# A change to a kernel

A Trainium2 kernel in raw Bass. Each change is traced through the code before it is run; then its result is given, and at the end why.

## The inputs

From the reference program:

~~~python
kernel_name = 'mk_adj_preln_d4_adj_r2_0ffb12'
~~~

The reference program's inputs, by name, type and shape:

~~~text
x: float32 [8, 2048, 128]
adj: float32 [2048, 2048]
L0_gnn_W: float32 [128, 128]
L1_gnn_W: float32 [128, 128]
L1_gnn_a: float32 [256, 1]
L2_gnn_Wg0: float32 [128, 128]
L2_gnn_bg0: float32 [128]
L2_gnn_Wg1: float32 [128, 128]
L2_gnn_bg1: float32 [128]
L2_gnn_Wih: float32 [4, 512, 128]
L2_gnn_Whh: float32 [4, 512, 128]
L2_gnn_bih: float32 [4, 512]
L2_gnn_bhh: float32 [4, 512]
L3_gnn_W1: float32 [256, 128]
L3_gnn_b1: float32 [256]
L3_gnn_g1: float32 [256]
L3_gnn_be1: float32 [256]
L3_gnn_W2: float32 [128, 256]
L3_gnn_b2: float32 [128]
L3_gnn_g2: float32 [128]
L3_gnn_be2: float32 [128]
~~~

## The kernel

This version passes the check below. Parts that the changes do not touch are left out, as marked.

~~~python
import concourse.bass as bass
from concourse import mybir
from contextlib import ExitStack
F32 = mybir.dt.float32
F32R = mybir.dt.float32r
U8 = mybir.dt.uint8
I32 = mybir.dt.int32
ALU = mybir.AluOpType
ACT = mybir.ActivationFunctionType
AX = mybir.AxisListType
P = 128
B, N, D = 8, 2048, 128
# ... lines 13 to 17 left out
SKIP = 4
HALF = T // 2
SPREAD = 40.0
class Tile:
# ... lines 22 to 36 left out
    def within(self, lo, hi):
        return self.i is not None or lo <= self.off < hi
def run_slots(eng, slot, n, head=2, tail=3):
    for t in range(head):
        slot(Tile(t))
    with eng.Fori(head // 2, (n - tail) // 2) as i:
# ... lines 43 to 58 left out
class Program:
# ... lines 60 to 73 left out
    def sems(self, name, n=2):
        return [self.sem(f"{name}{k}") for k in range(n)]
# ... lines 76 to 79 left out
class LayerNorm:
# ... lines 81 to 95 left out
    def vector(self, dve, t, x, later, part=None):
        lo, hi = part or (0, self.blocks)
        for b in range(lo, hi):
            last = dve.bn_stats(self.six[:, b], x[:, b])
        if hi < self.blocks:
# ... lines 101 to 108 left out
        if later:
# ... lines 110 to 115 left out
    def pool(self, pool, t, done, later):
        if later:
            pool.wait_ge(done, t)
        pool.wait_ge(self.measured, t + 1)
        pool.tensor_tensor(self.scale[:, :], self.var_eps[:, :], self.half[:, :], ALU.pow).then_inc(self.power, 1)
        pool.wait_ge(self.power, t + 1)
        pool.tensor_tensor(self.shift[:, :], self.minus_mean[:, :], self.scale[:, :],
                           ALU.mult).then_inc(self.scaled, 1)
    def scalar(self, act, t, x, out, done, part=None):
        lo, hi = part or (0, self.blocks)
        if lo == 0:
            act.wait_ge(self.scaled, t + 1)
        for b in range(lo, hi):
            last = act.activation(out[:, b], x[:, b], ACT.Relu, bias=self.shift[:, b:b + 1],
                                  scale=self.scale[:, b:b + 1])
        if hi == self.blocks:
            last.then_inc(done, 1)
def prepare(prog, io, keep, x, adj, a_col, wc_t):
# ... lines 134 to 136 left out
    with ExitStack() as ctx:
# ... lines 138 to 142 left out
        ln = LayerNorm(prog, ctx, "pln", B)
        x_in, h_out = prog.sems("px_in"), prog.sems("ph_out")
# ... lines 145 to 182 left out
        with ExitStack() as c2:
            stage = prog.sb(c2, "stage", [P, 2, T, P])
            at = prog.sb(c2, "at", [P, 2, T, P])
# ... lines 186 to 199 left out
            an_out = prog.sems("an_out")
            at_out = prog.sems("at_out")
            mask_out = prog.sems("mask_out")
# ... lines 203 to 207 left out
            def _(sp):
                def slot(t):
                    if t.within(0, T):
                        if t.within(2, T):
                            sp.wait_ge(ln_done, t.n - 1)
                            sp.dma_start(xt[:, t.par], x_tiles[t.n]).then_inc(x_in[t.par], 16)
                        sp.wait_ge(copied, t.n * 2 + 2)
                        sp.dma_start(io["adjT"][t.n], at[:, t.par]).then_inc(at_out[t.par], 16)
                        sp.wait_ge(normed, t.n + 1)
                        sp.dma_start(io["anorm"][t.n], an[:, t.par]).then_inc(an_out[t.par], 16)
                        sp.wait_ge(masked, t.n + 1)
                        sp.dma_start(io["mT"][t.n], mt[:, t.par]).then_inc(mask_out[t.par], 16)
                    if t.within(1, T + 1):
                        u = t - 1
                        sp.wait_ge(ln_done, u.n + 1)
                        sp.dma_start(io["h0"][u.n], ht[:, u.par]).then_inc(h_out[u.par], 16)
# ... lines 224 to 230 left out
            def _(act):
                def slot(t):
# ... lines 233 to 238 left out
                    if t.within(1, T + 1):
# ... lines 240 to 243 left out
                        for h in range(2):
                            act.wait_ge(turned, u.n * 2 + h + 1)
                            for c in range(HALF):
                                k = h * HALF + c
                                last = act.activation(at[:, u.par, k], pt[:, h, c], ACT.Copy,
                                                      accum_out=part[:, u.par, k:k + 1])
                            last.then_inc(copied, 1)
                    if t.within(2, T + 2):
# ... lines 252 to 254 left out
                        ln.scalar(act, u.n, xt[:, u.par], ht[:, u.par], ln_done)
# ... lines 256 to 259 left out
            def _(dve):
# ... lines 261 to 269 left out
                def slot(t):
                    if t.within(0, T):
                        dve.wait_ge(copied, t.n * 2 + 2)
                        if t.within(2, T):
                            dve.wait_ge(an_out[t.par], t.pair * 16)
                        dve.tensor_tensor(an[:, t.par], at[:, t.par], a_sb[:, :, bass.ts(t.n, P)],
                                          ALU.add).then_inc(added, 1)
                        dve.wait_ge(added, t.n + 1)
                        dve.tensor_scalar(an[:, t.par], an[:, t.par], 0.5, 0.0, ALU.mult,
                                          ALU.max).then_inc(normed, 1)
                        if t.within(2, T):
                            dve.wait_ge(mask_out[t.par], t.pair * 16)
                        dve.tensor_scalar(mt[:, t.par], at[:, t.par], 0.0, None, ALU.not_equal).then_inc(masked, 1)
                        if t.within(1, T):
                            dve.wait_ge(totalled, t.n * 3)
                        dve.wait_ge(normed, t.n + 1)
                        dve.tensor_reduce(small[:, 0], an[:, t.par], AX.X, ALU.add).then_inc(totalled, 1)
                        dve.tensor_tensor(col, col, part[:, t.par], ALU.add).then_inc(totalled, 1)
                        dve.wait_ge(totalled, t.n * 3 + 2)
                        dve.tensor_tensor(sym, sym, small[:, 0], ALU.add).then_inc(totalled, 1)
                        dve.wait_ge(x_in[t.par], t.pair * 16 + 16)
                        ln.vector(dve, t.n, xt[:, t.par], t.within(1, T))
# ... lines 292 to 305 left out
                dve.tensor_tensor(keep["deg3"][:, :], deg, dia, ALU.subtract).then_inc(ready, 1)
# ... lines 307 to 311 left out
            def _(pool):
                pool.memset(keep["halves"][:, :], -0.5).then_inc(powered, 1)
                pool.wait_ge(powered, 1)
                ln.pool_setup(pool)
                run_slots(pool, lambda t: ln.pool(pool, t.n, ln_done, t.within(1, T)), T, 2, 2)
# ... lines 317 to 320 left out
                def slot(t):
                    if t.within(0, T):
                        pe.wait_ge(staged, t.n + 1)
                        for h in range(2):
                            if t.within(1, T):
                                pe.wait_ge(copied, t.n * 2 + h - 1)
                            for c in range(HALF):
                                last = pe.transpose(pt[:, h, c], stage[:, t.par, h * HALF + c], ident[:, :])
                            last.then_inc(turned, 1)
# ... lines 330 to 332 left out
def product(prog, io, keep, name, adj_d, h_in, weights, kind, x_in_d=None):
# ... lines 334 to 337 left out
    with ExitStack() as ctx:
# ... lines 339 to 353 left out
        ln = LayerNorm(prog, ctx, n_("ln"), B) if uses_x else None
# ... lines 355 to 361 left out
        g_in = prog.sems(n_("g_in"), 4)
# ... lines 363 to 367 left out
        h_in_s = prog.sems(n_("h_in"))
        x_in_s = prog.sems(n_("x_in")) if uses_x else None
# ... lines 370 to 376 left out
        h_done = prog.sem(n_("h_done"))
        x_out = prog.sems(n_("x_out"))
# ... lines 379 to 397 left out
        def _(sp):
# ... lines 399 to 411 left out
            def slot(t):
# ... lines 413 to 423 left out
                if t.within(LAG, T + LAG):
# ... lines 425 to 428 left out
                    if kind in ("L0", "L2a"):
                        sp.wait_ge(h_done, u.n + 1)
                        sp.dma_start(io["h1" if kind == "L0" else "h2b"][u.n], hn[:, :, :]).then_inc(h_out, 16)
                    if kind == "L2b":
                        sp.wait_ge(h_done, u.n + 1)
# ... lines 434 to 438 left out
                if t.within(0, T):
                    if uses_x:
                        if t.within(2, T):
                            sp.wait_ge(x_out[t.par], t.pair * 16)
                            sp.wait_ge(h_done, t.n - 1)
# ... lines 444 to 450 left out
        def _(act):
# ... lines 452 to 462 left out
            def slot(t):
                if t.within(0, T - 1):
                    split(t + 1)
                if uses_x and t.within(LAG, T + LAG):
                    u = t - LAG
                    if u.within(1, T):
                        act.wait_ge(h_out, u.n * 16)
                        act.wait_ge(projected_s, u.n)
                    ln.scalar(act, u.n, xt[:, u.par], hn[:, :, :], h_done)
                if t.within(1, T + 1):
                    u = t - 1
                    act.wait_ge(turned, u.n + 1)
                    if u.within(1, T):
                        act.wait_ge(projected, u.n * halves)
                    act.activation(ut[:, :, :], pt[:, :, :], ACT.Copy).then_inc(ut_ready, 1)
            run_slots(act, slot, *slots)
        if uses_x:
            @block.gpsimd
            def _(pool):
                ln.pool_setup(pool)
                pool.tensor_tensor(keep["dinv3"][:, :], keep["deg3"][:, :], keep["halves"][:, :], ALU.pow)
                run_slots(pool, lambda t: ln.pool(pool, t.n, h_done, t.within(1, T)), T, 2, 2)
        @block.vector
        def _(dve):
            links = Chain(dve, own, {"L0": 4, "L2a": 1, "L2b": 1, "L3": 0}[kind])
            evac_link = Chain(dve, own2, 1)
            def split(t):
# ... lines 490 to 492 left out
                dve.tensor_tensor(a_lo[:, t.par], a_raw[:, :, :], a_hi[:, t.par].bitcast(F32),
                                  ALU.subtract).then_inc(a_low, 1)
            split(Tile(0))
            for s in range(T):
                dve.wait_ge(g_high, s + 1)
                h2 = ring[s % 4][:, :, :].rearrange("p b f -> p (b f)")
                if scale is None:
                    dve.tensor_tensor(g_lo[:, s], h2, g_hi[:, s].bitcast(F32), ALU.subtract).then_inc(g_low, 1)
                else:
                    dve.scalar_tensor_tensor(g_lo[:, s], h2, scale[:, s:s + 1], g_hi[:, s].bitcast(F32),
                                             ALU.mult, ALU.subtract).then_inc(g_low, 1)
# ... lines 504 to 522 left out
            def tail(u, part):
                if kind == "L0" and part == 1:
                    links.step(u.n)
                    dve.wait_ge(h_done, u.n + 1)
# ... lines 527 to 536 left out
                if kind == "L0":
# ... lines 538 to 542 left out
                    ln.vector(dve, u.n, xt[:, u.par], u.within(1, T))
                if kind in ("L2a", "L2b"):
# ... lines 545 to 554 left out
                    dve.tensor_scalar(hn[:, :, :], hn[:, :, :], 0.0, None, ALU.max).then_inc(h_done, 1)
# ... lines 556 to 565 left out
            def slot(t):
                if t.within(1, T + 1):
                    evacuate(t - 1)
                if kind == "L0" and t.within(LAG, T + LAG):
                    tail(t - LAG, 0)
                if t.within(0, T - 1):
                    split(t + 1)
                if t.within(LAG, T + LAG):
                    tail(t - LAG, 1 if kind == "L0" else 0)
            run_slots(dve, slot, *slots)
        @block.tensor
        def _(pe):
# ... lines 578 to 601 left out
            def project(u, k):
# ... lines 603 to 606 left out
                elif u.within(1, T):
                    pe.wait_ge(x_done if kind == "L0" else h_done, u.n)
# ... lines 609 to 616 left out
            def slot(t):
                pieces = [(0, 5), (5, 11), (11, T)]
                for j, (s0, s1) in enumerate(pieces):
                    if t.within(0, T):
                        main(t, s0, s1)
                    if t.within(1, T + 1):
                        if j == 0:
                            turn(t - 1)
                        elif j - 1 < halves:
                            project(t - 1, j - 1)
# ... lines 627 to 640 left out
def attention_ranges(prog, io, keep, weights, shared):
    nc = prog.nc
    bounds, factors = shared["bounds"], shared["factors"]
    with ExitStack() as ctx:
        ends = prog.sb(ctx, "g_ends", [P, 2, B])
# ... lines 646 to 684 left out
        def _(pe):
# ... lines 686 to 688 left out
            pe.transpose(ps[0:2 * B, 1, 0:P], ends[:, :, :].rearrange("p k b -> p (k b)"),
# ... lines 690 to 698 left out
        def _(dve):
            own = s["ends_own"]
            dve.tensor_reduce(ends[:, 0], s2[:, :, :], AX.X, ALU.max).then_inc(own, 1)
            dve.tensor_reduce(ends[:, 1], s2[:, :, :], AX.X, ALU.min).then_inc(own, 1)
            dve.wait_ge(own, 2)
            dve.tensor_scalar(ends[:, 1], ends[:, 1], -1.0, None, ALU.mult).then_inc(own, 1)
# ... lines 705 to 713 left out
            dve.tensor_tensor(dist[:, 1], s2[:, :, :], over(bounds[:, 0], T), ALU.subtract).then_inc(s["drawn"], 1)
            dve.wait_ge(s["drawn"], 2)
            dve.tensor_scalar(dist[:, 0], dist[:, 0], 0.0, ALPHA - 1.0, ALU.max, ALU.mult).then_inc(s["drawn"], 1)
            dve.tensor_tensor(bounds[:, 2], bounds[:, 0], bounds[:, 1], ALU.subtract).then_inc(s["known"], 1)
# ... lines 718 to 725 left out
def attention_near(prog, io, keep, shared):
# ... lines 727 to 736 left out
    with ExitStack() as ctx:
# ... lines 738 to 749 left out
        ln = LayerNorm(prog, ctx, "nln", T)
        ident = keep["ident"]
        sem, sems = (lambda s: prog.sem(f"n_{s}")), (lambda s: prog.sems(f"n_{s}"))
        ones_set, cols_set = sem("ones_set"), sem("cols_set")
        h_in, r_in = sems("h_in"), sems("r_in")
# ... lines 755 to 758 left out
        h_done, h_out = sem("h_done"), sem("h_out")
# ... lines 760 to 763 left out
        def _(sp):
            with sp.If(wide_flag(sp, shared) == 0):
# ... lines 766 to 773 left out
                def store(b):
                    sp.wait_ge(x_done, b.n * QUARTERS + QUARTERS)
                    sp.dma_start(batch_view(io["x2"])[b.n], xt[:, :, :]).then_inc(x_out, 16)
                    sp.wait_ge(h_done, b.n + 1)
                    sp.dma_start(batch_view(io["h2"])[b.n], hn[:, :, :]).then_inc(h_out, 16)
                inputs(Tile(0))
                def slot(b):
                    if b.within(0, B - 1):
                        inputs(b + 1)
                    if b.within(2, B + 1):
                        store(b - 2)
                    if b.within(1, B + 1):
                        if b.within(2, B + 1):
                            sp.wait_ge(x_out, b.n * 16 - 16)
                        sp.dma_start(xt[:, :, :], batch_view(io["x1"])[b.n - 1]).then_inc(x_in, 16)
# ... lines 789 to 793 left out
        def _(pool):
            with pool.If(wide_flag(pool, shared) == 0):
                ln.pool_setup(pool)
                pool.memset(hb[:, :, :, D:D + 1], 1.0).then_inc(ones_set, 1)
                run_slots(pool, lambda b: ln.pool(pool, b.n, h_done, b.within(1, B)), B, 2, 2)
        @block.scalar
        def _(act):
            with act.If(wide_flag(act, shared) == 0):
# ... lines 802 to 805 left out
                def normalise(b, blocks):
                    if blocks[0] == 0 and b.within(1, B):
                        act.wait_ge(h_out, b.n * 16)
                    ln.scalar(act, b.n, xt[:, :, :], hn[:, :, :], h_done, blocks)
# ... lines 810 to 817 left out
                def slot(b):
                    for j in range(T):
                        if b.within(0, B):
                            raise_over(b, j)
                        if b.within(1, B + 1) and j in COPY:
                            copy_turned(b - 1, COPY.index(j))
                        if b.within(1, B + 1) and j in NORMALISE:
                            normalise(b - 1, NORMALISE[j])
                batches(act, slot)
        @block.vector
        def _(dve):
            with dve.If(wide_flag(dve, shared) == 0):
# ... lines 830 to 866 left out
                def slot(b):
                    for j in range(T):
                        if b.within(0, B):
                            mask(b, j)
                        if b.within(1, B + 1) and j == DIVIDE:
                            divide(b - 1)
                        if b.within(1, B + 1) and j in ADD:
                            q = ADD.index(j)
                            add(b - 1, q)
                            dve.wait_ge(x_done, b.n * QUARTERS - QUARTERS + q + 1)
                            ln.vector(dve, b.n - 1, xt[:, :, :], b.within(2, B + 1), (QT * q, QT * q + QT))
                        if b.within(0, B - 1) and j == COLUMNS:
                            columns(b + 1)
                batches(dve, slot)
        @block.tensor
        def _(pe):
            with pe.If(wide_flag(pe, shared) == 0):
# ... lines 884 to 910 left out
                def slot(b):
                    for j in range(T):
                        if b.within(0, B):
                            accumulate(b, j)
                        if b.within(1, B + 1) and j in TURN:
                            turn(b - 1, TURN.index(j))
                        if b.within(1, B + 1) and j in PROJECT:
                            project(b - 1, PROJECT.index(j))
                batches(pe, slot)
def attention_wide(prog, io, keep, shared):
# ... lines 921 to 928 left out
    with ExitStack() as ctx:
# ... lines 930 to 942 left out
        low = prog.sb(ctx, "c_low", [P, 2])
# ... lines 944 to 948 left out
        ln = LayerNorm(prog, ctx, "cln", T)
        ident = keep["ident"]
        sem, sems = (lambda s: prog.sem(f"c_{s}")), (lambda s: prog.sems(f"c_{s}"))
        ones_set, mrow_set, adj_in = sem("ones_set"), sem("mrow_set"), sems("adj_in")
        h_in, row_in = sems("h_in"), sem("row_in")
        max_own, maxed = sem("max_own"), sem("maxed")
        r_turned, r_copied, r_out, r_in = sem("r_turned"), sem("r_copied"), sem("r_out"), sems("r_in")
# ... lines 956 to 959 left out
        h_done, h_out = sem("h_done"), sem("h_out")
# ... lines 961 to 964 left out
        def _(sp):
            with sp.If(wide_flag(sp, shared) == 1):
# ... lines 967 to 983 left out
                def store(b):
                    sp.wait_ge(h_done, b.n + 1)
# ... lines 986 to 989 left out
                def slot(b):
                    if b.within(0, B - 1):
                        inputs(b + 1)
                    if b.within(2, B + 1):
                        store(b - 2)
                    if b.within(1, B + 1):
                        if b.within(2, B + 1):
                            sp.wait_ge(x_out, b.n * 16 - 16)
                        sp.dma_start(xt[:, :, :], batch_view(io["x1"])[b.n - 1]).then_inc(x_in, 16)
                    if b.within(0, B - 1):
                        spread_rows(b + 1)
# ... lines 1001 to 1005 left out
        def _(pool):
            with pool.If(wide_flag(pool, shared) == 1):
                ln.pool_setup(pool)
                pool.memset(hb[:, :, :, D:D + 1], 1.0).then_inc(ones_set, 1)
                run_slots(pool, lambda b: ln.pool(pool, b.n, h_done, b.within(1, B)), B, 2, 2)
        @block.scalar
        def _(act):
            with act.If(wide_flag(act, shared) == 1):
# ... lines 1014 to 1024 left out
                def normalise(b, blocks):
                    if blocks[0] == 0 and b.within(1, B):
                        act.wait_ge(h_out, b.n * 16)
                    ln.scalar(act, b.n, xt[:, :, :], hn[:, :, :], h_done, blocks)
                copy_rows(Tile(0))
                def slot(b):
                    for j in range(T):
                        if b.within(0, B):
                            act.wait_ge(z_ready, b.n * T + j + 1)
                            if j >= 2 or b.within(1, B):
                                act.wait_ge(masked, b.n * T + j - 1)
                            act.activation(e[:, j % 2], z[:, j % 2], ACT.Exp,
                                           bias=cols[:, b.par, 0, j:j + 1]).then_inc(exped, 1)
                        if b.within(1, B + 1) and j in COPY:
                            copy_turned(b - 1, COPY.index(j))
                        if b.within(0, B - 1) and j == COPY_ROWS:
                            copy_rows(b + 1)
                        if b.within(1, B + 1) and j in NORMALISE:
                            normalise(b - 1, NORMALISE[j])
                batches(act, slot)
        @block.vector
        def _(dve):
            with dve.If(wide_flag(dve, shared) == 1):
                def maxima(b):
# ... lines 1049 to 1052 left out
                    own.link(dve.tensor_scalar(low[:, 0:2], bounds[:, 1:3, bass.ds(b.n, 1)].squeeze(2), 1.0, None,
# ... lines 1054 to 1059 left out
                    dve.tensor_scalar(s2row[:, :], s2row[:, :], low[:, 0:1], None,
                                      ALU.subtract).then_inc(maxed, 1)
# ... lines 1062 to 1067 left out
                    own.link(dve.scalar_tensor_tensor(tmp, m, low[:, 0:1], s1, ALU.add, ALU.add))
                    own.link(dve.scalar_tensor_tensor(m, tmp, ALPHA, tmp, ALU.mult, ALU.max))
                    dve.tensor_tensor(rcol[:, 0], s1, m, ALU.subtract)
                    own.link(dve.tensor_scalar(tmp, s1, ALPHA, None, ALU.mult))
                    own.link(dve.tensor_tensor(rcol[:, 1], tmp, m, ALU.subtract))
# ... lines 1073 to 1110 left out
                def slot(b):
                    for j in range(T):
                        if b.within(0, B):
                            exponents(b, j)
                            if j >= 2:
                                mask(b, j - 1)
                        if b.within(1, B + 1) and j == 0:
                            mask(b - 1, T - 1)
                        if b.within(1, B + 1) and j == 1:
                            divide(b - 1)
                        if b.within(0, B) and j == 1:
                            mask(b, 0)
                        if b.within(1, B + 1) and j in ADD:
                            add(b - 1, ADD.index(j))
                        if b.within(1, B + 1) and j == MEASURE:
                            dve.wait_ge(x_done, b.n * QUARTERS)
                            ln.vector(dve, b.n - 1, xt[:, :, :], b.within(2, B + 1))
                        if b.within(0, B - 1) and j == MAXIMA:
                            maxima(b + 1)
                batches(dve, slot)
        @block.tensor
        def _(pe):
            with pe.If(wide_flag(pe, shared) == 1):
# ... lines 1134 to 1165 left out
                turn_rows(Tile(0))
                def slot(b):
                    for j in range(T):
                        if b.within(0, B):
                            accumulate(b, j)
                        if b.within(1, B + 1) and j in TURN:
                            turn(b - 1, TURN.index(j))
                        if b.within(1, B + 1) and j in PROJECT:
                            project(b - 1, PROJECT.index(j))
                        if b.within(0, B - 1) and j == TURN_ROWS:
                            turn_rows(b + 1)
                batches(pe, slot)
RESIDUE_AT = (2, 1, 0, 3)
THIRD_AT = (0, 171, 342)
def column_of(n):
    w, s = divmod(n, SKIP)
    a, c = divmod(w, 3)
    return RESIDUE_AT[s] * 512 + THIRD_AT[c] + a
class Unit:
    def __init__(self, p, q, size, runs, length, kept, source):
        self.p, self.q, self.size = p, q, size
        self.runs, self.length, self.kept = runs, length, kept
        self.source = source
    @property
    def last(self):
        return self.q == self.p - 1
    @property
    def rising(self):
        return self.runs == sorted(self.runs)
def lstm_units():
    block = lambda s: RESIDUE_AT[s] * 512
    units = [Unit(1, 0, 512, [block(s)], 512, 512, -1) for s in range(SKIP)]
    for first in (0, 2):
# ... lines 1199 to 1205 stand in the diff
    for q in range(SKIP):
        units.append(Unit(4, q, 512, [block(q)], 512, 512, (10, 13, 13, 10)[q]))
    return units
def runs_of(tile, starts, length):
    if len(starts) == 1:
        return tile[:, starts[0]:starts[0] + length]
    first = tile[:, starts[0]:starts[0] + 1]
    return bass.AP(first.tensor, first.offset, [list(first.ap[0]), [starts[1] - starts[0], 2], [1, length]])
def halves_of(ap, unit, kept):
    if len(unit.runs) == 1:
        return ap
    return ap.rearrange("p (r d) -> p r d", r=2)[:, :, 0:kept]
def recurrences(prog, io, keep, weights):
    nc = prog.nc
    units = lstm_units()
    NU = len(units)
    GATES = {True: (2, 0, 3), False: (2, 0, 1, 3)}
    gates = [GATES[u.q == 0] for u in units]
    before = [sum(len(g) for g in gates[:k]) for k in range(NU + 1)]
    NG = before[NU]
    with ExitStack() as ctx:
        G4 = 4 * D
        w_hi = prog.sb(ctx, "r_w_hi", [P, 2, SKIP, G4], F32R)
        w_lo = prog.sb(ctx, "r_w_lo", [P, 2, SKIP, G4], F32R)
        bias = prog.sb(ctx, "r_bias", [P, 3, SKIP, 4])
        pair = range(2)
        raw = [prog.sb(ctx, f"r_raw{k}", [P, N]) for k in pair]
        raw_hi = [prog.sb(ctx, f"r_raw_hi{k}", [P, N], F32R) for k in pair]
        raw_lo = [prog.sb(ctx, f"r_raw_lo{k}", [P, N], F32R) for k in pair]
        hx = [prog.sb(ctx, f"r_hx{k}", [P, N]) for k in pair]
        hx_hi = [prog.sb(ctx, f"r_hx_hi{k}", [P, N], F32R) for k in pair]
        hx_lo = [prog.sb(ctx, f"r_hx_lo{k}", [P, N], F32R) for k in pair]
        gate = [prog.sb(ctx, f"r_gate{k}", [P, 4, 512]) for k in pair]
        cell = [prog.sb(ctx, f"r_cell{k}", [P, 2, 512]) for k in pair]
        tc = [prog.sb(ctx, f"r_tc{k}", [P, 512]) for k in pair]
        st = [prog.sb(ctx, f"r_st{k}", [P, 512]) for k in pair]
        st_hi = [prog.sb(ctx, f"r_st_hi{k}", [P, 512], F32R) for k in pair]
        st_lo = [prog.sb(ctx, f"r_st_lo{k}", [P, 512], F32R) for k in pair]
        xt = [prog.sb(ctx, f"r_xt{k}", [P, T, D]) for k in pair]
        hn = prog.sb(ctx, "r_hn", [P, T, D])[:, :, :]
        hn_last = raw[0][:, :].rearrange("p (t f) -> p t f", f=D)
        ps = [prog.ps(ctx, f"r_ps{k}", [P, 4, 512]) for k in pair]
        ident = keep["ident"]
        ln = LayerNorm(prog, ctx, "rln", T)
        sem, sems = (lambda s: prog.sem(f"r_{s}")), (lambda s: prog.sems(f"r_{s}"))
        w_in, b_in, w_high, w_split = sem("w_in"), sem("b_in"), sem("w_high"), sem("w_split")
        b_ready = sem("b_ready")
# ... lines 1253 to 1259 stand in the diff
        batch_view = lambda d: d.rearrange("t p b f -> b p t f")
        with ExitStack() as c1:
            block = c1.enter_context(nc.Block())
            @block.sync
            def _(sp):
                for k, name in enumerate(("wih", "whh")):
                    sp.dma_start(hx[k][:, :].rearrange("p (l g) -> p l g", g=G4), weights[name]).then_inc(w_in, 16)
                for k, name in enumerate(("bih", "bhh")):
                    sp.dma_start(bias[:, k], weights[name]).then_inc(b_in, 16)
                for k in pair:
                    sp.dma_start(raw[k][:, :], io["hT"][k]).then_inc(h_in[k], 16)
            @block.scalar
            def _(act):
                act.wait_ge(w_in, 32)
                for k in range(2):
                    act.activation(w_hi[:, k].rearrange("p l g -> p (l g)"), hx[k][:, :], ACT.Copy).then_inc(w_high, 1)
                for k in pair:
                    act.wait_ge(h_in[k], 16)
                    act.activation(raw_hi[k][:, :], raw[k][:, :], ACT.Copy).then_inc(raw_high[k], 1)
            @block.vector
            def _(dve):
                dve.wait_ge(b_in, 32)
                dve.tensor_tensor(bias[:, 2], bias[:, 0], bias[:, 1], ALU.add).then_inc(b_ready, 1)
                for k in range(2):
                    dve.wait_ge(w_high, k + 1)
                    dve.tensor_tensor(w_lo[:, k].rearrange("p l g -> p (l g)"), hx[k][:, :],
                                      w_hi[:, k].rearrange("p l g -> p (l g)").bitcast(F32),
                                      ALU.subtract).then_inc(w_split, 1)
                for k in pair:
                    dve.wait_ge(raw_high[k], 1)
                    dve.tensor_tensor(raw_lo[k][:, :], raw[k][:, :], raw_hi[k][:, :].bitcast(F32),
                                      ALU.subtract).then_inc(raw_split[k], 1)
        block = ctx.enter_context(nc.Block())
        NPAIR = B // 2
# ... lines 1294 to 1299 stand in the diff
                     **{12 + n: (1, part) for n, part in enumerate(PARTS)}}
        def pairs(eng, slot, peeled=2):
            for i in range(peeled):
                slot(i, True, i > 0)
            with eng.Fori(peeled, NPAIR) as i:
                slot(i, True, True)
            slot(NPAIR, False, True)
        def result(i, k):
            return hn_last if k and isinstance(i, int) and i == NPAIR - 1 else hn
        def later(i):
            return not isinstance(i, int) or i > 0
        def free(n):
            return units[n].q == 0 and units[n].source < n - 1
        def turns(n):
            yield 0, ((n - 1, 1) if n and free(n) else None), free(n)
            yield 1, ((n, 0) if free(n) else None), n + 1 < NU and free(n + 1)
        @block.sync
        def _(sp):
            def load_x(i, k):
                sp.dma_start(xt[k][:, :, :], batch_view(io["x2"])[i * 2 + k]).then_inc(x_in[k], 16)
            def next_h(i):
                for k in pair:
                    sp.wait_ge(raw_split[k], i + 1)
                    sp.dma_start(raw[k][:, :], io["hT"][(i + 1) * 2 + k]).then_inc(h_in[k], 16)
            def store(i, load):
                for k in pair:
                    sp.wait_ge(x_done, i * 2 + k + 1)
                    sp.dma_start(batch_view(io["x3"])[i * 2 + k], xt[k][:, :, :]).then_inc(x_out[k], 16)
                for k in pair:
                    sp.wait_ge(h_done, i * 2 + k + 1)
                    out = h_out if result(i, k) is hn else last_out
                    sp.dma_start(batch_view(io["h3"])[i * 2 + k], result(i, k)).then_inc(out, 16)
                    if load:
                        sp.wait_ge(x_out[k], i * 16 + 16)
                        load_x(i + 1, k)
            for k in pair:
                load_x(0, k)
            next_h(0)
            with sp.Fori(1, NPAIR - 1) as i:
                next_h(i)
                store(i - 1, True)
            store(NPAIR - 2, True)
            store(NPAIR - 1, False)
            sp.wait_ge(h_out, 16 * (B - 1))
            sp.wait_ge(last_out, 16)
            for k in pair:
                sp.wait_ge(x_out[k], 16 * NPAIR)
# ... lines 1347 to 1368 stand in the diff
                size = units[n].size
                for j, g in enumerate(gates[n]):
                    if n > 0 or later(i):
                        if j == 0:
                            act.wait_ge(cell_ready[k], i * NU + n)
                        if g == 3:
                            act.wait_ge(state[k], i * NU + n)
                    act.wait_ge(summed[k], i * NG + before[n] + j + 1)
                    act.activation(gate[k][:, g, 0:size], ps[k][:, g, 0:size],
                                   ACT.Tanh if g == 2 else ACT.Sigmoid,
                                   bias=bias[:, 2, units[n].p - 1, g:g + 1]).then_inc(activated[k], 1)
                    if late and j == 1:
                        squash(i, *late)
            def squash(i, n, k):
                size = units[n].size
                act.wait_ge(cell_ready[k], i * NU + n + 1)
                act.activation(tc[k][:, 0:size], cell[k][:, 0, 0:size], ACT.Tanh).then_inc(squashed[k], 1)
            def normalise(i, k, blocks):
                b = i * 2 + k
                if blocks[0] == 0 and (k or later(i)) and result(i, k) is hn:
                    act.wait_ge(h_out, b * 16)
                ln.scalar(act, b, xt[k][:, :, :], result(i, k), h_done, blocks)
            def split_next(i, k):
                act.wait_ge(h_in[k], i * 16 + 32)
                act.activation(raw_hi[k][:, :], raw[k][:, :], ACT.Copy).then_inc(raw_high[k], 1)
            def slot(i, stream, rest):
                for n in range(NU):
                    if stream:
                        for k, late, put_off in turns(n):
                            evaluate(i, n, k, late)
                            if not put_off:
                                squash(i, n, k)
                    if rest and n in NORMALISE:
                        normalise(i - 1, *NORMALISE[n])
                    if n in SPLIT and isinstance(i, int) and i < NPAIR - 1:
                        split_next(i, SPLIT[n])
                    if n in SPLIT and not isinstance(i, int):
                        with act.If(i < NPAIR - 1):
                            split_next(i, SPLIT[n])
            pairs(act, slot)
        @block.vector
        def _(dve):
            def update(i, n, k):
                size, q = units[n].size, units[n].q
                c, ig = cell[k][:, 0, 0:size], cell[k][:, 1, 0:size]
                ga = lambda g: gate[k][:, g, 0:size]
                at = i * NG + before[n]
                dve.wait_ge(activated[k], at + 2)
                if q == 0:
                    dve.tensor_tensor(c, ga(0), ga(2), ALU.mult).then_inc(cell_ready[k], 1)
                else:
                    done = sum(1 for u in units[:n] if u.q)
                    total = sum(1 for u in units if u.q)
                    own_at = (i * total + done) * 2
                    dve.tensor_tensor(ig, ga(0), ga(2), ALU.mult).then_inc(own[k], 1)
                    dve.wait_ge(activated[k], at + 3)
                    dve.tensor_tensor(c, ga(1), c, ALU.mult).then_inc(own[k], 1)
                    dve.wait_ge(own[k], own_at + 2)
                    dve.tensor_tensor(c, c, ig, ALU.add).then_inc(cell_ready[k], 1)
            def output(i, n, k):
                unit = units[n]
                o, c = gate[k][:, 3, 0:unit.size], tc[k][:, 0:unit.size]
                if unit.last:
                    o, c = halves_of(o, unit, unit.kept), halves_of(c, unit, unit.kept)
                    h, hi, lo = (runs_of(t[k], unit.runs, unit.kept) for t in (hx, hx_hi, hx_lo))
                else:
                    h, hi, lo = (t[k][:, 0:unit.size] for t in (st, st_hi, st_lo))
                if n == 0 and later(i):
                    dve.wait_ge(summed[k], i * NG)
                dve.wait_ge(activated[k], i * NG + before[n + 1])
                dve.wait_ge(squashed[k], i * NU + n + 1)
# ... lines 1440 to 1446 stand in the diff
            def add(i, k):
                dve.wait_ge(x_in[k], i * 16 + 16)
                dve.wait_ge(turned, i * 2 + k + 1)
                dve.tensor_tensor(xt[k][:, :, :], ps[k][:, :, :].rearrange("p g (c f) -> p (g c) f", f=D),
                                  xt[k][:, :, :], ALU.add).then_inc(x_done, 1)
            def slot(i, stream, rest):
                if rest:
                    add(i - 1, 0)
                    if stream:
                        add(i - 1, 1)
                for n in range(NU):
                    if stream:
                        for k, late, put_off in turns(n):
                            update(i, n, k)
                            if late:
                                output(i, *late)
                            if not put_off:
                                output(i, n, k)
                    if rest and n in MEASURE:
                        k, part = MEASURE[n]
                        if not stream and n == 4:
                            add(i - 1, 1)
                        if part[0] == 0:
                            dve.wait_ge(x_done, i * 2 - 1 + k)
                        ln.vector(dve, i * 2 - 2 + k, xt[k][:, :, :], k > 0 or later(i - 1), part)
            pairs(dve, slot)
        @block.tensor
        def _(pe):
            def gates_of(i, n, k):
                unit = units[n]
                p, q, size = unit.p, unit.q, unit.size
# ... lines 1478 to 1484 stand in the diff
                if n == 0:
                    if later(i):
                        pe.wait_ge(x_done, i * 2 - 1 + k)
                else:
                    pe.wait_ge(activated[k], i * NG + before[n])
                for g in gates[n]:
                    for m, (w, h) in enumerate(x_parts):
                        wg = w[:, 0, p - 1, g * D:(g + 1) * D]
                        if unit.rising:
                            last = pe.matmul(halves_of(ps[k][:, g, 0:size], unit, unit.length), wg,
                                             runs_of(h[k], unit.runs, unit.length), start=(m == 0),
                                             stop=(q == 0 and m == 2))
                            continue
                        for r, at in enumerate(unit.runs):
                            last = pe.matmul(ps[k][:, g, r * unit.length:(r + 1) * unit.length], wg,
                                             h[k][:, at:at + unit.length], start=(m == 0 and r == 0),
                                             stop=(q == 0 and m == 2), skip_group_check=True)
# ... lines 1502 to 1508 stand in the diff
                                             h[k][:, 0:size], start=False, stop=(m == 2),
                                             skip_group_check=not unit.rising)
                        last.then_inc(summed[k], 1)
            def slot(i, stream, rest):
                if not stream:
                    return
                for n in range(NU):
                    for k in pair:
                        gates_of(i, n, k)
                for k in pair:
                    pe.wait_ge(activated[k], i * NG + NG)
                    pe.wait_ge(state[k], i * NU + NU)
                    for t in range(T):
                        last = pe.transpose(ps[k][:, t // 4, (t % 4) * D:(t % 4 + 1) * D],
                                            hx[k][:, t * P:(t + 1) * P], ident[:, :])
                    last.then_inc(turned, 1)
            pairs(pe, slot, 1)
def perceptron(prog, io, keep, weights, out):
    nc = prog.nc
    with ExitStack() as ctx:
        w2 = prog.sb(ctx, "m_w2", [P, 2, D])
        vec = prog.sb(ctx, "m_vec", [P, 9])
        z = prog.sb(ctx, "m_z", [P, 2, 2, W])
        hid = prog.sb(ctx, "m_hid", [P, 2, 2, W])
        o2 = prog.sb(ctx, "m_o2", [P, T, W])
        bn2 = prog.sb(ctx, "m_bn2", [P, 2 * T, 6])
        mv = prog.sb(ctx, "m_mv", [P, 3, 2])
        var = prog.sb(ctx, "m_var", [P, 3])
        aff = prog.sb(ctx, "m_aff", [P, 3, 4])
        carrier = prog.sb(ctx, "m_carrier", [P, 2])
        y = prog.sb(ctx, "m_y", [P, 2, W])
        x_all = prog.sb(ctx, "m_x_all", [P, T, B, D])
        po = prog.ps(ctx, "m_po", [P, 2, 512])
        pt = prog.ps(ctx, "m_pt", [P, 2, B, D])
        sem, sems = (lambda s: prog.sem(f"m_{s}")), (lambda s: prog.sems(f"m_{s}"))
        w_in, v_in, powered, aff_own = (sem(s) for s in ("w_in", "v_in", "powered", "aff_own"))
        z_in, x_in, x_out = sems("z_in"), sems("x_in"), sem("x_out")
# ... lines 1546 to 1568 left out
        def affine(dve, j, stats, k0):
# ... lines 1570 to 1574 left out
            step.link(dve.tensor_tensor(aff[:, j, 3:4], vec[:, k0:k0 + 1], aff[:, j, 2:3], ALU.subtract))
# ... lines 1576 to 1709 left out
~~~

## The check

Each version is built for the chip and then run in the instruction-level simulator with its race detector on. The run must end, and the outputs must be finite and agree with the reference within bounds. A version can fail by a data race, a semaphore race, a deadlock, NaN or inf, wrong values, a read of memory that it has not written, or a refusal by the build. The simulator fills memory that was never written with NaN and refuses most reads of bytes that still belong to an earlier tile.

## Change 1, to the kernel above

~~~diff
--- before.py
+++ after.py
@@ -1199,7 +1199,7 @@
         for q in range(2):
             units.append(Unit(2, q, 512, [block(first + q)], 512, 512, first + q))
     piece = lambda m: block(m % SKIP) + THIRD_AT[m // SKIP]
-    for g, length, kept, sources in ((2, 170, 170, (5, 7, 7)), (0, 172, 171, (7, 5, 5))):
+    for g, length, kept, sources in ((2, 170, 170, (5, 7, 7)), (0, 172, 171, (7, 10, 5))):
         for q in range(3):
             units.append(Unit(3, q, 2 * length, [piece(3 * g + q), piece(3 * g + 3 + q)], length, kept,
                               sources[q]))
@@ -1253,7 +1253,7 @@
         h_in, raw_high, raw_split = sems("h_in"), sems("raw_high"), sems("raw_split")
         summed, activated = sems("summed"), sems("activated")
         own, cell_ready, squashed = sems("own"), sems("cell_ready"), sems("squashed")
-        state, high, low = sems("state"), sems("high"), sems("low")
+        state, high, low, rest_set = sems("state"), sems("high"), sems("low"), sems("rest_set")
         x_in, x_out = sems("x_in"), sems("x_out")
         turned, x_done, h_done, h_out, last_out = (sem(s) for s in (
             "turned", "x_done", "h_done", "h_out", "last_out"))
@@ -1294,6 +1294,10 @@
         NRAW = sum(u.p == 1 for u in units)
         SPLIT = {NRAW + 5: 0, NRAW + 12: 1}
         NL = NU - 1
+        ends = [n for n in range(NL) if units[n].last]
+        NE, NI = len(ends), NL - len(ends)
+        def ends_until(n):
+            return sum(m < n for m in ends)
         PARTS = [(t, t + 4) for t in range(0, T, 4)]
         MEASURE = {n: (n // 4, PARTS[n % 4]) for n in range(8)}
         NORMALISE = {**{5 + n: (0, part) for n, part in enumerate(PARTS)},
@@ -1347,22 +1351,32 @@
         @block.gpsimd
         def _(pool):
             ln.pool_setup(pool)
-            def split_next(i):
-                for k in pair:
-                    pool.wait_ge(summed[k], i * NG + before[NRAW])
-                    pool.wait_ge(raw_high[k], i + 2)
-                    pool.tensor_tensor(raw_lo[k][:, :], raw[k][:, :], raw_hi[k][:, :].bitcast(F32),
-                                       ALU.subtract).then_inc(raw_split[k], 1)
-            split_next(0)
-            for b in range(2):
-                ln.pool(pool, b, h_done, b > 0)
-            split_next(1)
-            with pool.Fori(2, NPAIR - 1) as i:
-                for k in pair:
-                    ln.pool(pool, i * 2 - 2 + k, h_done, True)
-                split_next(i)
-            for b in range(B - 4, B):
-                ln.pool(pool, b, h_done, True)
+            def split_next(i, k):
+                pool.wait_ge(summed[k], i * NG + before[NRAW])
+                pool.wait_ge(raw_high[k], i + 2)
+                pool.tensor_tensor(raw_lo[k][:, :], raw[k][:, :], raw_hi[k][:, :].bitcast(F32),
+                                   ALU.subtract).then_inc(raw_split[k], 1)
+            def rest_of(i, n, k):
+                h, hi, lo = (runs_of(t[k], units[n].runs, units[n].kept) for t in (hx, hx_hi, hx_lo))
+                pool.wait_ge(high[k], i * NL + n + 1)
+                pool.wait_ge(state[k], i * NU + n + 1)
+                pool.tensor_tensor(lo, h, hi.bitcast(F32), ALU.subtract).then_inc(rest_set[k], 1)
+            def slot(i, stream, rest):
+                for n in range(NU):
+                    if stream and n in ends:
+                        for k in pair:
+                            rest_of(i, n, k)
+                    if rest and n == 4:
+                        ln.pool(pool, i * 2 - 2, h_done, later(i - 1))
+                    if rest and n == 9:
+                        ln.pool(pool, i * 2 - 1, h_done, True)
+                    for k, at in enumerate((14, 17)):
+                        if n == at and isinstance(i, int) and i < NPAIR - 1:
+                            split_next(i, k)
+                        if n == at and not isinstance(i, int):
+                            with pool.If(i < NPAIR - 1):
+                                split_next(i, k)
+            pairs(pool, slot)
         @block.scalar
         def _(act):
             def evaluate(i, n, k, late):
@@ -1440,7 +1454,7 @@
                 if n < NL:
                     dve.tensor_tensor(hi, o, c, ALU.mult).then_inc(high[k], 1)
                 dve.tensor_tensor(h, o, c, ALU.mult).then_inc(state[k], 1)
-                if n < NL:
+                if not unit.last:
                     dve.wait_ge(high[k], i * NL + n + 1)
                     dve.wait_ge(state[k], i * NU + n + 1)
                     dve.tensor_tensor(lo, h, hi.bitcast(F32), ALU.subtract).then_inc(low[k], 1)
@@ -1478,7 +1492,7 @@
                 if n == 0:
                     pe.wait_ge(raw_split[k], i + 1)
                 elif p > 1:
-                    pe.wait_ge(low[k], i * NL + unit.source + 1)
+                    pe.wait_ge(rest_set[k], i * NE + ends_until(unit.source + 1))
                 x_hi, x_lo = (raw_hi, raw_lo) if p == 1 else (hx_hi, hx_lo)
                 x_parts = [(w_hi, x_hi), (w_hi, x_lo), (w_lo, x_hi)]
                 h_parts = [(w_hi, st_hi), (w_hi, st_lo), (w_lo, st_hi)]
@@ -1502,7 +1516,7 @@
                     if q == 0:
                         last.then_inc(summed[k], 1)
                 if q:
-                    pe.wait_ge(low[k], i * NL + n)
+                    pe.wait_ge(low[k], i * NI + n - ends_until(n))
                     for g in gates[n]:
                         for m, (w, h) in enumerate(h_parts):
                             last = pe.matmul(ps[k][:, g, 0:size], w[:, 1, p - 1, g * D:(g + 1) * D],
~~~

### Trace

1. Hunks in order.
   - Unit table: unit 12's source goes from 5 to 10.
   - Semaphores: the pair `rest_set[0..1]` is added.
   - Constants: `ends`, `NE`, `NI`, `ends_until` are added.
   - GpSimd: the program is rebuilt on `pairs`, with `rest_of` writing `hx_lo`, `ln.pool` at n=4 and n=9, and `split_next` at n=14 (k=0) and n=17 (k=1).
   - Vector: the `lo` subtract and `low` increment stay only for units that are not `last`.
   - PE: the x-part wait moves to `rest_set`, and the h-part wait gets a new `low` count.

2. Unit table by hand. n=0..3 have p=1 (all last); 4..7 have p=2 (5, 7 last); 8..10 are p=3, g=2 (10 last); 11..13 are p=3, g=0 (13 last); 14..17 are p=4 (17 last). NU=18, NL=17. `ends` = 0,1,2,3,5,7,10,13, so NE=8 and NI=9. Non-last units are 4,6,8,9,11,12,14,15,16, nine of them, which matches NI.

3. `low` counts. The wait is `i * NI + n - ends_until(n)`. n=5: 5-4=1 (unit 4). n=7: 7-5=2. n=9: 9-6=3. n=10: 4. n=12: 12-7=5 (4,6,8,9,11). n=13: 6. n=15: 15-8=7. n=17: 9. Each q>0 unit has a non-last n-1, and the count names exactly it. For i=2 the base is 18, two full trips.

4. `rest_set` counts. Source 0 gives 1, 1 gives 2, 3 gives 4, 5 gives 5, 7 gives 6, 10 gives 7, 13 gives 8. Pool raises it once per end and per k, in the same order. Counts agree on the first, middle and last trips.

5. Does each source cover every column that Pool now writes late? Block starts: s=0 at 1024, s=1 at 512, s=2 at 0, s=3 at 1536. Unit 10 writes 1366..1535 and 1878..2047. Unit 13 writes 0..170 and 683..853. Unit 12 reads 512..683 and 1195..1366, so its padding column 1366 is unit 10's. The old source 5 would leave that column open, and the edit to 10 closes it. Unit 11 reads 1024..1195 and 1536..1707: unit 7 suffices. Unit 13 reads 0..171 and 683..854: unit 5 suffices. Unit 8 reads 171..340 and 854..1023: unit 5. Units 9 and 10 need 7. Unit 14 needs 10, 15 and 16 need 13, 17 needs 10. `free` asks for q == 0, so unit 12's source does not alter `turns`.

6. Can Pool overwrite `hx_lo` under a PE read? `rest_of(n)` waits `state` for n; the vector output of n waits `activated` through `before[n + 1]`, so PE has finished unit n. PE units that may run ahead: unit 11 against `rest_of(10)`, 14 against 13, 8 against 7, 6 and 7 against 5, 4..6 against 3. Their columns are disjoint, by step 5.

7. Can the Vector engine overwrite `hx` or `hx_hi` while Pool still reads them?
   - Output 5 (block 512) follows PE unit 5, which waited count 2, covering `rest_of(1)`.
   - Output 7 follows count 4.
   - Output 10 follows count 6, covering ends 0 and 7.
   - Output 13 follows count 5, covering 2 and 5.
   - Output 17 writes `hx` 1536..2047 after count 7, covering end 10.
   - The next pair's outputs 0..3 follow count 8 from unit 15.

   All close through `summed` and `activated`.

8. Removed block: for end units the vector waits on `high` and `state` vanish. Who needed them? Pool takes the same two waits for its reads. ACT rewrites gate 3 only after `act.wait_ge(state[k], i * NU + n)`, and `squash(n)` rewrites `tc` after that same evaluate. The `high` multiply's reads of gate 3 and `tc` precede the `state` multiply on the vector queue, which the Trainium skill's TensorE page calls strict FIFO. The next update writes `cell`, whose last read was ordered by `squashed`. No reader of the new products remains on Vector except the non-last subtract, which keeps its waits.

9. Operand legality. `rest_of` is a GpSimd `tensor_tensor` on SBUF with F32 inputs and F32R output, the form the old Pool `split_next` used; the two-run pattern with `.bitcast(F32)` is the one Vector used. It steps along the row only. No PSUM operand appears.

10. LayerNorm order on Pool. slot(1): b=0 (`later(0)` False) and b=1; i=2: 2,3; i=3: 4,5; slot(4): 6,7. Eight calls in order, as `power` and `scaled` counting needs. Lines 101 to 108 and 110 to 115 are left out; the `later` branch stands after the early exit, so any wait there falls at a tile's last part, n=3 or n=7.

11. Deadlock at n=4? Pool's `ln.pool(2i-2)` follows `rest_of(3, 1)`. That needs Vector `output(3, 1)`, put off to slot 4, and ACT `squash(3, 1)` inside `evaluate(4, 0)`. PE unit 4 needs only count 1. Vector reaches its n=7 part later than slot 4, and ACT normalises at n=5. No cycle.

12. Deadlock at n=9? `ln.pool(2i-1)` waits `h_done` >= 2i-1, finished by ACT at n=8. Units up to 8 need count 5, and units 9..11 need count 6, both already given by Pool before n=9. ACT needs the result at n=12. Unit 12 needs `rest_of(10, 0)`, which follows. No cycle here either.

13. Splits. i=0, 1 are unconditional, i=2 passes the `If`, i=3 skips, slot(4) skips: three per k, with the prologue making 4. Pool at 14 waits `raw_high[0]` from ACT n=9, and at 17 `raw_high[1]` from ACT n=16; ACT needs nothing from Pool past `rest_of(13)` there. `next_h(i)` needs splits of i-1, from the earlier trip; SP's preceding `store(i - 2)` needs `h_done` 2i-2, reached at n=15 of trip i-1. `raw_lo` is rewritten after `summed` at `before[4]`. For `hn_last`, `raw[0]`'s last split read precedes trip 3's PE start.

14. Weighing: two more semaphores are taken, and the allocator lines are left out, a small unknown. The riskiest new access is unit 12's read of `hx_lo` column 1366, closed by source 10 and `pe.wait_ge(rest_set[k], ...)`. No fault was met, so a pass is expected.

Verdict before the run: it passes the check (chance of passing: 88 in 100).

### Result

The version passed the check. It also gave the right result on a Trainium2 chip.

## Why change 1 passed

A near version failed with a data race:

~~~text
RaceCondition: Single-core race (core 0)
READ(r_hx_lo0) without proper synchronization with prior op WRITE(r_hx_lo0) which is Pool instruction #111, but this READ is only synchronized with Pool instructions through #110.
Prior Instruction I-13182 :  PL TensorTensor wait:S[r_state0]>=11 out=[dt.float32r@r_hx_lo0_set+1366:[[2048, 128], [512, 2], [1, 170]]] in=[dt.float32@r_hx0_set+1366:[[2048, 128], [512, 2], [1, 170]], dt.float32@r_hx_hi0_set+1366:[[2048, 128], [512, 2], [1, 170]]] op=AluOpType.subtract  update:S[r_rest_set0]++1
[cut]
~~~

From that version to this one:

~~~diff
--- before.py
+++ after.py
@@ -1200,5 +1200,5 @@
             units.append(Unit(2, q, 512, [block(first + q)], 512, 512, first + q))
     piece = lambda m: block(m % SKIP) + THIRD_AT[m // SKIP]
-    for g, length, kept, sources in ((2, 170, 170, (5, 7, 7)), (0, 172, 171, (7, 5, 5))):
+    for g, length, kept, sources in ((2, 170, 170, (5, 7, 7)), (0, 172, 171, (7, 10, 5))):
         for q in range(3):
             units.append(Unit(3, q, 2 * length, [piece(3 * g + q), piece(3 * g + 3 + q)], length, kept,
~~~

The riskiest place is unit 12. Its second run starts at `piece(4)` = 1024 + 171 = 1195 and is 172 wide, so PE reads `hx_lo` through column 1366. Unit 10 writes 1366..1535, now on Pool through `rest_of`. Source 10 makes `pe.wait_ge(rest_set[k], i * NE + ends_until(unit.source + 1))` wait for 7, which includes unit 10.

The near version had source 5 there, so that wait asked for 5, and unit 11 had already brought PE only to 6. Its message names the Pool write at `r_hx_lo0_set+1366`, runs of 170, after `S[r_state0]>=11`: unit 10 of the first pair. The message does not name the reader's instruction; likely it is unit 12's matmul with `x_lo`. The rule comes from the message: a read must be synchronised with the prior write.

Source 5 also stood in the kernel before the change. There Vector made unit 10's `lo`. For k=0, `squash` of (10, 1) waits for `cell_ready[1]` from `update(10, 1)`, issued after that subtract, and it precedes gate 3 of (11, 0), which PE awaits. Moving the subtract to Pool cut this link.

The column lies beyond `kept` = 171, so its result is dropped; the race concerned padding.

The trace in hindsight. The forecast was right. Step 5 decided it: it places unit 12's padding column 1366 in unit 10's range and says that the old source 5 "would leave that column open", which the near version's message bears out. Steps 3 and 4 recount correctly: nine non-last units, and `rest_set` values 1, 2, 3, 4, 5, 6, 7, 8. Step 6's list omits PE unit 4 against `rest_of(1)` and `rest_of(2)`, and unit 5 against `rest_of(2)`; those columns are disjoint too. Unit 5 reads the columns that `rest_of(1)` writes, but it waits for count 2 and cannot run ahead of it.



Step 10 rested partly on the left-out lines of `LayerNorm.vector`, and step 14 left the semaphore allocation open. The pass settles both for the build and the simulator, and the run on the chip gave the right result as well.

To carry over. When a producer moves to another engine, recheck each consumer's wait against every column it reads, padding included, because an order that came free from the old engine's queue is lost.
